# Two-layer graph attention block with residual addition and layer normalization

A Trainium2 kernel in raw Bass, and a series of changes to it. Each change is traced through the code, then its result is given.

The kernel runs a multi-head graph attention layer, an ELU, a single-head graph attention layer, a residual addition and a layer normalization over a batch of graphs. It is a software pipeline of `STEPS` steps, in which step `t` computes on graphs `t + 1` to `t - 6` at different stages; the first `LOOP0` steps and the last ones are unrolled, and the middle runs in a `Fori` loop of `BODY` steps. Each engine has its own instruction stream: the sync engine loads and stores pairs of graphs, the tensor engine makes products and transposes in PSUM, and the vector, scalar and GPSIMD engines split, normalize and copy. Several fp32 products are split into high and low `F32R` parts. The SBUF buffers of a graph's data have two, four or eight slots, and counting semaphores alone order the engines, both when data is made and when a slot is used again.

## The inputs

The reference program's inputs, by name, type and shape:

~~~text
x: float32 [64, 128, 256]
adj: int32 [64, 128, 128]
L0_gnn_W1: float32 [256, 512]
L0_gnn_att_src1: float32 [4, 128]
L0_gnn_att_dst1: float32 [4, 128]
L0_gnn_b1: float32 [512]
L0_gnn_W2: float32 [512, 256]
L0_gnn_att_src2: float32 [1, 256]
L0_gnn_att_dst2: float32 [1, 256]
L0_gnn_b2: float32 [256]
~~~

## The kernel

This version passes the check below.

~~~python
from contextlib import ExitStack
import concourse.bass as bass
from concourse import mybir
P = 128
ALU = mybir.AluOpType
ACT = mybir.ActivationFunctionType
AX = mybir.AxisListType
F32 = mybir.dt.float32
F32R = mybir.dt.float32r
BF16 = mybir.dt.bfloat16
I32 = mybir.dt.int32
NEG_SLOPE = 0.2
LN_EPS = 1e-5
MASKED = -(2.0 ** 100)
def gat_block_program(nc, x, xT, adj, W1, W1T, att1_cols, b1, W2, att2_b2, out):
    PAIRS, N, PAIR, D = x.shape
    B = PAIRS * PAIR
    F, H, _ = att1_cols.shape
    HF = H * F
    DO = W2.shape[1]
    assert N == P and F == P and D % P == 0 and DO == D
    KC = D // P
    HG = 2
    HH = H // HG
    GW = HH * F + 2 * HH
    NS = 2 * H
    SPLIT = 3
    Q = 32
    assert SPLIT * H <= Q
    SRC, TGT, TGT_POS = DO, DO + 1, DO + 2
    W2C = DO + 4
    POS = 1 / NEG_SLOPE - 1
    RING = 8
    BODY = 2 * RING
    EARLY = H - 1
    LAST = 6
    ctx = ExitStack()
    with ctx:
        def sb(name, shape, dt=F32):
            return ctx.enter_context(nc.sbuf_tensor(name, shape, dt))
        def psum(name, shape, dt=F32):
            return ctx.enter_context(nc.psum_tensor(name, shape, dt))
        def sem(name):
            return ctx.enter_context(nc.semaphore(name))
        w1 = sb("w1", [P, KC, HG, HH * F])
        w1_hi = sb("w1_hi", [P, KC, HG, GW], F32R)
        w1_lo = sb("w1_lo", [P, KC, HG, GW], F32R)
        w1T = sb("w1T", [P, H, KC, P])
        w2 = sb("w2", [P, H, W2C])
        w2_hi = sb("w2_hi", [P, H, W2C], F32R)
        w2_lo = sb("w2_lo", [P, H, W2C], F32R)
        bias1 = sb("bias1", [P, HG, HH * F])
        bias2 = sb("bias2", [P, W2C])
        att1 = sb("att1", [P, H, 2])
        b1_all = sb("b1_all", [P, HG, HH * F])
        att2_all = sb("att2_all", [P, 3, DO])
        prod2 = sb("prod2", [P, 3, H, DO])
        ones_r = sb("ones_r", [P, P], F32R)
        ident_r = sb("ident_r", [P, P], F32R)
        ones = sb("ones", [P, P])
        ident = sb("ident", [P, P])
        ident_bf = sb("ident_bf", [P, P], BF16)
        mask_ident = sb("mask_ident", [P, H, P], BF16)
        edge_limit = sb("edge_limit", [P, P])
        part_of = sb("part_of", [2 * Q, H])
        any_part = sb("any_part", [Q, 1])
        src_of = sb("src_of", [Q, H, P], BF16)
        minus_half = sb("minus_half", [P, 1])
        ln_eps = sb("ln_eps", [P, 1])
        zeros = sb("zeros", [P, NS])
        minus_one = sb("minus_one", [P, 1])
        x_sb = sb("x_sb", [P, RING, D])
        xT_sb = sb("xT_sb", [P, RING, KC, P])
        adj_sb = sb("adj_sb", [P, RING, P], I32)
        no_edge = sb("no_edge", [P, RING, P], BF16)
        xT_hi = sb("xT_hi", [P, 2, KC, P], F32R)
        xT_lo = sb("xT_lo", [P, 2, KC, P], F32R)
        xl = sb("xl", [P, 4, HG, GW])
        parts = sb("parts", [P, 2, P // Q, Q], BF16)
        rest = sb("rest", [P, 2, NS])
        src_rows = sb("src_rows", [Q, 2, P], BF16)
        pair_left = sb("pair_left", [2 * Q, 2, P], BF16)
        pair_right = sb("pair_right", [2 * Q, 2, H, P], BF16)
        pos1 = sb("pos1", [P, 2, H, P])
        neg_lrelu1 = sb("neg_lrelu1", [P, 2, H, P])
        negmax1 = sb("negmax1", [P, 2, H])
        prob1 = sb("prob1", [P, 2, H, P])
        den1 = sb("den1", [P, 2, H])
        rden1 = sb("rden1", [P, 2, H])
        attn1 = sb("attn1", [P, 2, H, P])
        attn1T = sb("attn1T", [P, 2, H, P])
        expu = sb("expu", [P, 2, H, P])
        hT = sb("hT", [P, 2, H, P])
        hT_hi = sb("hT_hi", [P, 2, H, P], F32R)
        hT_lo = sb("hT_lo", [P, 2, H, P], F32R)
        xl2 = sb("xl2", [P, 2, W2C])
        src2_hi = sb("src2_hi", [P, 2, 1], F32R)
        src2_lo = sb("src2_lo", [P, 2, 1], F32R)
        score2 = sb("score2", [P, 2, P])
        pos2 = sb("pos2", [P, 2, P])
        neg_lrelu2 = sb("neg_lrelu2", [P, 2, P])
        negmax2 = sb("negmax2", [P, 2])
        prob2 = sb("prob2", [P, 2, P])
        den2 = sb("den2", [P, 2])
        rden2 = sb("rden2", [P, 2])
        prob2T = sb("prob2T", [P, 2, P])
        resid = sb("resid", [P, 2, D])
        stats = sb("stats", [P, 2, 6])
        meanvar = sb("meanvar", [P, 2, 2])
        vareps = sb("vareps", [P, 2])
        rstd = sb("rstd", [P, 2])
        y_sb = sb("y_sb", [P, 4, D])
        ps_small = psum("ps_small", [P, 512])
        ps_xl = psum("ps_xl", [P, HG, 512])
        ps_z1 = psum("ps_z1", [P, H, P])
        ps_pT = psum("ps_pT", [P, H, P])
        ps_u = psum("ps_u", [P, H, P])
        ps_xl2 = psum("ps_xl2", [P, 512])
        ps_l2 = psum("ps_l2", [P, 512])
        ps_z2 = ps_small[:, 0:P]
        ps_rows = ps_small[:, 0:P].bitcast(BF16)[:, 0:P]
        ps_p2T = ps_l2[:, 0:P]
        ps_u2 = ps_l2[:, 0:DO]
        ps_w1_scores = ps_l2[:, 0:KC * NS].rearrange("p (c j n) -> p c j n", c=KC, j=HG)
        w1_in = sem("w1_in")
        w1T_in = sem("w1T_in")
        b1_in = sem("b1_in")
        w2_in = sem("w2_in")
        consts_ready = sem("consts_ready")
        mask_ident_ready = sem("mask_ident_ready")
        w1_hi_ready = sem("w1_hi_ready")
        w1_ready = sem("w1_ready")
        w1_scores_made = sem("w1_scores_made")
        w2_scores_ready = sem("w2_scores_ready")
        w2_hi_ready = sem("w2_hi_ready")
        w2_ready = sem("w2_ready")
        colsum_made = sem("colsum_made")
        bias2_ready = sem("bias2_ready")
        setup_step = sem("setup_step")
        x_in = [sem(f"x_in{k}") for k in range(RING // PAIR)]
        xT_in = [sem(f"xT_in{k}") for k in range(RING // PAIR)]
        adj_in = [sem(f"adj_in{k}") for k in range(RING // PAIR)]
        y_out = [sem(f"y_out{k}") for k in range(2)]
        xl_made = sem("xl_made")
        rows_made = sem("rows_made")
        z1_made = sem("z1_made")
        pT_made = sem("pT_made")
        u_made = sem("u_made")
        xl2_made = sem("xl2_made")
        z2_made = sem("z2_made")
        p2T_made = sem("p2T_made")
        u2_made = sem("u2_made")
        pos1_done = sem("pos1_done")
        prob1_done = sem("prob1_done")
        attn1T_done = sem("attn1T_done")
        rows_done = sem("rows_done")
        expu_done = sem("expu_done")
        h_hi_done = sem("h_hi_done")
        score2_done = sem("score2_done")
        prob2_done = sem("prob2_done")
        prob2T_done = sem("prob2T_done")
        mask_done = sem("mask_done")
        x_hi_done = sem("x_hi_done")
        scores_done = sem("scores_done")
        xl_done = sem("xl_done")
        src_pairs_done = sem("src_pairs_done")
        max1_done = sem("max1_done")
        rden1_done = sem("rden1_done")
        hT_done = sem("hT_done")
        scores2_done = sem("scores2_done")
        src2_done = sem("src2_done")
        xl2_done = sem("xl2_done")
        max2_done = sem("max2_done")
        rden2_done = sem("rden2_done")
        resid_done = sem("resid_done")
        stats_done = sem("stats_done")
        meanvar_done = sem("meanvar_done")
        y_done = sem("y_done")
        rest_done = sem("rest_done")
        mid_done = sem("mid_done")
        parts_done = sem("parts_done")
        attn1_done = sem("attn1_done")
        x_lo_done = sem("x_lo_done")
        h_lo_done = sem("h_lo_done")
        vareps_done = sem("vareps_done")
        rstd_done = sem("rstd_done")
        STEPS = B + LAST
        LOOP0 = LAST + 4
        LOOPS = (B - 2 * PAIR - LOOP0) // BODY
        LOOP1 = LOOP0 + LOOPS * BODY
        def run_steps(eng, step):
            for t in range(LOOP0):
                step(0, t)
            with eng.Fori(0, LOOPS, 1) as i:
                for k in range(LOOP0, LOOP0 + BODY):
                    step(i, k)
            for t in range(LOOP1, STEPS):
                step(0, t)
        def live(t, lag):
            return not isinstance(t, int) or 0 <= t - lag < B
        def begun(t, lag):
            return not isinstance(t, int) or t >= lag
        block = ctx.enter_context(nc.Block())
        @block.sync
        def _(sp):
            def pair_of(ap, q):
                if isinstance(q, int):
                    return ap[q]
                return ap[bass.ds(q, 1)].rearrange("q n k d -> (q n) k d")
            def load_xT(q, k):
                slot = k % (RING // PAIR)
                if k * PAIR >= RING:
                    sp.wait_ge(x_lo_done, q * PAIR + PAIR - RING)
                sp.dma_start(xT_sb[:, slot * PAIR:slot * PAIR + PAIR].rearrange("p g c n -> p g (c n)"),
                             pair_of(xT, q)).then_inc(xT_in[slot], 16)
            def load_adj(q, k):
                slot = k % (RING // PAIR)
                if k * PAIR >= RING:
                    sp.wait_ge(mask_done, q * PAIR + PAIR - RING)
                sp.dma_start(adj_sb[:, slot * PAIR:slot * PAIR + PAIR, :], pair_of(adj, q)).then_inc(adj_in[slot], 16)
            def load_x(q, k):
                slot = k % (RING // PAIR)
                if k * PAIR >= RING:
                    sp.wait_ge(resid_done, q * PAIR + PAIR - RING)
                sp.dma_start(x_sb[:, slot * PAIR:slot * PAIR + PAIR, :], pair_of(x, q)).then_inc(x_in[slot], 16)
            def step(i, k):
                t = BODY * i + k
                q = BODY // PAIR * i
                if k % PAIR == 0 and live(t, -2 * PAIR):
                    load_xT(q + k // PAIR + 2, k // PAIR + 2)
                    load_adj(q + k // PAIR + 2, k // PAIR + 2)
                if k % PAIR == 0 and live(t, 0):
                    load_x(q + k // PAIR, k // PAIR)
                if (k - LAST) % PAIR == PAIR - 1 and live(t, LAST):
                    slot = (k - LAST) // PAIR % 2
                    sp.wait_ge(y_done, t - LAST + 1)
                    sp.dma_start(pair_of(out, q + (k - LAST) // PAIR),
                                 y_sb[:, slot * PAIR:slot * PAIR + PAIR, :]).then_inc(y_out[slot], 16)
            sp.dma_start(w1T[:].rearrange("p h c k -> p (h c k)"), W1T).then_inc(w1T_in, 16)
            load_xT(0, 0)
            load_adj(0, 0)
            sp.dma_start(w2[:, :, 0:DO], W2.rearrange("(h p) n -> p h n", p=P)).then_inc(w2_in, 16)
            load_xT(1, 1)
            load_adj(1, 1)
            run_steps(sp, step)
            for s in y_out:
                sp.wait_ge(s, 16 * (PAIRS // 2))
        @block.gpsimd
        def _(pool):
            nc.gpsimd.memset(ones[:], 1.0).then_inc(consts_ready, 1)
            nc.gpsimd.memset(edge_limit[:], 0.0).then_inc(consts_ready, 1)
            pool.wait_ge(consts_ready, 2)
            nc.gpsimd.affine_select(out=ident[:], in_=ones[:], compare_op=ALU.is_equal, fill=0.0, base=0,
                                    pattern=[[-1, P]], channel_multiplier=1).then_inc(consts_ready, 1)
            nc.gpsimd.affine_select(out=edge_limit[:], in_=edge_limit[:], compare_op=ALU.not_equal, fill=-3e38, base=0,
                                    pattern=[[-1, P]], channel_multiplier=1).then_inc(consts_ready, 1)
            nc.gpsimd.memset(minus_half[:], -0.5).then_inc(consts_ready, 1)
            nc.gpsimd.memset(minus_one[:], -1.0).then_inc(consts_ready, 1)
            nc.gpsimd.memset(ln_eps[:], LN_EPS).then_inc(consts_ready, 1)
            nc.gpsimd.memset(zeros[:], 0.0).then_inc(consts_ready, 1)
            nc.gpsimd.memset(parts[:], 0.0).then_inc(consts_ready, 1)
            nc.gpsimd.memset(w2[:, :, TGT_POS + 1:W2C], 0.0).then_inc(consts_ready, 1)
            pool.wait_ge(consts_ready, 10)
            pool.wait_ge(w1_hi_ready, 1)
            nc.gpsimd.tensor_tensor(w1_lo[:, KC - 1, HG - 1, 0:HH * F], w1[:, KC - 1, HG - 1],
                                    w1_hi[:, KC - 1, HG - 1, 0:HH * F].bitcast(F32), ALU.subtract).then_inc(w1_ready, 1)
            def split_x(i, k):
                t = BODY * i + k
                if begun(t, 2):
                    pool.wait_ge(xl_made, t - 1)
                pool.wait_ge(x_hi_done, t + 1)
                nc.gpsimd.tensor_tensor(xT_lo[:, k % 2], xT_sb[:, k % RING], xT_hi[:, k % 2].bitcast(F32),
                                        ALU.subtract).then_inc(x_lo_done, 1)
            def step(i, k):
                t = BODY * i + k
                if live(t, 0):
                    by_group = lambda ap: ap.rearrange("p (j s h) -> p j s h", j=HG, s=2)
                    b = k % 2
                    score = xl[:, k % 4, :, HH * F:GW].rearrange("p j (s h) -> p j s h", s=2)
                    hi, mid, lo = (parts[:, b, 0:2, p * H:(p + 1) * H].rearrange("p s (j h) -> p j s h", j=HG) for p in range(SPLIT))
                    no_shift, rst = by_group(zeros[:]), by_group(rest[:, b, :])
                    pool.wait_ge(scores_done, t + 1)
                    nc.gpsimd.tensor_tensor(rst, score, hi, ALU.subtract).then_inc(rest_done, 1)
                    pool.wait_ge(rest_done, t + 1)
                    nc.gpsimd.tensor_tensor(mid, rst, no_shift, ALU.add).then_inc(mid_done, 1)
                    pool.wait_ge(mid_done, t + 1)
                    nc.gpsimd.tensor_tensor(lo, rst, mid, ALU.subtract).then_inc(parts_done, 1)
                if live(t, 1):
                    b = (k - 1) % 2
                    pool.wait_ge(rden1_done, t)
                    if begun(t, 3):
                        pool.wait_ge(pT_made, t - 2)
                    nc.gpsimd.tensor_tensor(attn1[:, b], prob1[:, b],
                                            rden1[:, b, :].unsqueeze(2).broadcast_to([P, H, P]),
                                            ALU.mult).then_inc(attn1_done, 1)
                if live(t, -1):
                    split_x(i, k + 1)
                if t_is(t, 0):
                    pool.wait_ge(w2_hi_ready, 1)
                    layer2_low(slice(0, DO))
                    pool.wait_ge(w2_hi_ready, 2)
                    layer2_low(slice(DO, W2C))
                if live(t, 0):
                    deviation(i, k)
                    split_h(i, k)
                else:
                    split_h(i, k)
                    deviation(i, k)
            def deviation(i, k):
                t = BODY * i + k
                if live(t, 5):
                    b = (k - 5) % 2
                    pool.wait_ge(meanvar_done, t - 4)
                    nc.gpsimd.tensor_tensor(vareps[:, b:b + 1], meanvar[:, b, 1:2], ln_eps[:], ALU.add).then_inc(vareps_done, 1)
                    pool.wait_ge(vareps_done, t - 4)
                    if begun(t, 7):
                        pool.wait_ge(y_done, t - 6)
                    nc.gpsimd.tensor_tensor(rstd[:, b:b + 1], vareps[:, b:b + 1], minus_half[:],
                                            ALU.pow).then_inc(rstd_done, 1)
            def split_h(i, k):
                t = BODY * i + k
                if live(t, 2):
                    b = (k - 2) % 2
                    if begun(t, 4):
                        pool.wait_ge(xl2_made, t - 3)
                    pool.wait_ge(h_hi_done, t - 1)
                    nc.gpsimd.tensor_tensor(hT_lo[:, b], hT[:, b], hT_hi[:, b].bitcast(F32), ALU.subtract).then_inc(h_lo_done, 1)
            def layer2_low(columns):
                nc.gpsimd.tensor_tensor(w2_lo[:, :, columns], w2[:, :, columns], w2_hi[:, :, columns].bitcast(F32),
                                        ALU.subtract).then_inc(w2_ready, 1)
            split_x(0, 0)
            run_steps(pool, step)
        @block.scalar
        def _(act):
            act.dma_start(att1[:], att1_cols).then_inc(w1T_in, 16)
            act.dma_start(w1[:].rearrange("p c j n -> p c (j n)"), W1.rearrange("(c p) n -> p c n", p=P)).then_inc(w1_in, 16)
            act.dma_start(b1_all[:].rearrange("p j n -> p (j n)"), b1.partition_broadcast(P)).then_inc(b1_in, 16)
            act.dma_start(att2_all[:].rearrange("p v n -> p (v n)"),
                          att2_b2.partition_broadcast(P)).then_inc(w2_in, 16)
            act.wait_ge(consts_ready, 10)
            nc.scalar.mul(mask_ident[:], ident[:].unsqueeze(1).broadcast_to([P, H, P]), MASKED).then_inc(mask_ident_ready, 1)
            def step(i, k):
                t = BODY * i + k
                if live(t, 0):
                    b = k % 2
                    act.wait_ge(rows_made, t + 1)
                    if begun(t, 2):
                        act.wait_ge(z1_made, t - 1)
                        act.wait_ge(src_pairs_done, t - 1)
                    nc.scalar.copy(src_rows[:, b], ps_rows[0:Q]).then_inc(rows_done, 1)
                    nc.scalar.copy(pair_left[Q:2 * Q, b], ps_rows[Q:2 * Q]).then_inc(rows_done, 1)
                if live(t, 2):
                    b = (k - 2) % 2
                    act.wait_ge(u_made, t - 1)
                    if begun(t, 4):
                        act.wait_ge(hT_done, t - 3)
                    nc.scalar.activation(expu[:, b], ps_u[:, :, :], ACT.Exp, bias=minus_one[:, 0:1]).then_inc(expu_done, 1)
                if live(t, 4):
                    b = (k - 4) % 2
                    act.wait_ge(p2T_made, t - 3)
                    if begun(t, 6):
                        act.wait_ge(u2_made, t - 5)
                    nc.scalar.copy(prob2T[:, b], ps_p2T).then_inc(prob2T_done, 1)
                if live(t, 0):
                    b = k % 2
                    act.wait_ge(z1_made, t + 1)
                    if begun(t, 2):
                        act.wait_ge(max1_done, t - 1)
                    nc.scalar.activation(pos1[:, b], ps_z1[:, :, :], ACT.Relu, scale=POS).then_inc(pos1_done, 1)
                if t_is(t, 0):
                    act.wait_ge(w2_scores_ready, 3 * H)
                    nc.scalar.copy(w2_hi[:, :, DO:W2C], w2[:, :, DO:W2C]).then_inc(w2_hi_ready, 1)
                if live(t, 2):
                    b = (k - 2) % 2
                    act.wait_ge(hT_done, t - 1)
                    if begun(t, 4):
                        act.wait_ge(xl2_made, t - 3)
                    nc.scalar.copy(hT_hi[:, b], hT[:, b]).then_inc(h_hi_done, 1)
                if live(t, 0):
                    pairs2_out(i, k)
                    attn1T_out(i, k)
                else:
                    attn1T_out(i, k)
                    pairs2_out(i, k)
                if live(t, 0):
                    b = k % 2
                    act.wait_ge(max1_done, t + 1)
                    if begun(t, 2):
                        act.wait_ge(attn1_done, t - 1)
                    for h in range(H // 2):
                        exp_head(b, h)
                if live(t, 3):
                    b = (k - 3) % 2
                    act.wait_ge(max2_done, t - 2)
                    if begun(t, 5):
                        act.wait_ge(p2T_made, t - 4)
                        act.wait_ge(rden2_done, t - 4)
                    nc.scalar.activation(prob2[:, b], neg_lrelu2[:, b], ACT.Exp, scale=-1.0, bias=negmax2[:, b:b + 1],
                                         accum_out=den2[:, b:b + 1]).then_inc(prob2_done, 1)
                if live(t, 0):
                    for h in range(H // 2, H):
                        last = exp_head(k % 2, h)
                    last.then_inc(prob1_done, 1)
            def pairs2_out(i, k):
                t = BODY * i + k
                if live(t, 3):
                    b = (k - 3) % 2
                    act.wait_ge(z2_made, t - 2)
                    if begun(t, 5):
                        act.wait_ge(max2_done, t - 4)
                    nc.scalar.activation(score2[:, b], ps_z2, ACT.Identity, bias=xl2[:, b, TGT:TGT + 1])
                    nc.scalar.activation(pos2[:, b], ps_z2, ACT.Relu, scale=POS,
                                         bias=xl2[:, b, TGT_POS:TGT_POS + 1]).then_inc(score2_done, 1)
            def attn1T_out(i, k):
                t = BODY * i + k
                if live(t, 1):
                    b = (k - 1) % 2
                    act.wait_ge(pT_made, t)
                    if begun(t, 3):
                        act.wait_ge(u_made, t - 2)
                    nc.scalar.copy(attn1T[:, b], ps_pT[:, :, :]).then_inc(attn1T_done, 1)
            def exp_head(b, h):
                return nc.scalar.activation(prob1[:, b, h], neg_lrelu1[:, b, h], ACT.Exp, scale=-1.0, bias=negmax1[:, b, h:h + 1],
                                            accum_out=den1[:, b, h:h + 1])
            act.wait_ge(w2_in, 16 * 2)
            nc.scalar.copy(w2_hi[:, :, 0:DO], w2[:, :, 0:DO]).then_inc(w2_hi_ready, 1)
            run_steps(act, step)
        @block.vector
        def _(dve):
            done = [0]
            def settle(last):
                done[0] += 1
                last.then_inc(setup_step, 1)
                dve.wait_ge(setup_step, done[0])
            def high_x(i, k):
                t = BODY * i + k
                dve.wait_ge(xT_in[k // PAIR % (RING // PAIR)], 16 * (BODY // RING * i + k // RING + 1))
                if begun(t, 2):
                    dve.wait_ge(xl_made, t - 1)
                nc.vector.tensor_copy(xT_hi[:, k % 2], xT_sb[:, k % RING]).then_inc(x_hi_done, 1)
            def layer2_scores(column):
                for h in range(H):
                    nc.vector.tensor_tensor_reduce(prod2[:, column - DO, h], w2[:, h, 0:DO], att2_all[:, int(column > SRC)],
                                                   POS if column == TGT_POS else 1.0, 0.0, ALU.mult, ALU.add,
                                                   w2[:, h, column:column + 1]).then_inc(w2_scores_ready, 1)
            def layer2_bias():
                dve.wait_ge(colsum_made, 1)
                nc.vector.tensor_tensor(bias2[:, 0:DO], att2_all[:, 2], ps_xl2[:, 0:DO], ALU.subtract).then_inc(bias2_ready, 1)
                nc.vector.tensor_scalar(bias2[:, DO:W2C], ps_xl2[:, DO:W2C], -1.0, None, ALU.mult).then_inc(bias2_ready, 1)
                dve.wait_ge(bias2_ready, 2)
            def step(i, k):
                t = BODY * i + k
                if live(t, 0):
                    dve.wait_ge(xl_made, t + 1)
                    if begun(t, 4):
                        dve.wait_ge(u_made, t - 3)
                    if begun(t, 4):
                        dve.wait_ge(parts_done, t - 3)
                    if begun(t, 2):
                        dve.wait_ge(rows_made, t - 1)
                    score = ps_xl[:, :, HH * F:GW]
                    nc.vector.tensor_copy(parts[:, k % 2, 0:2, 0:H].rearrange("p s (j h) -> p j s h", j=HG),
                                          score.rearrange("p j (s h) -> p j s h", s=2))
                    nc.vector.tensor_copy(xl[:, k % 4, :, HH * F:GW], score).then_inc(scores_done, 1)
                    nc.vector.tensor_tensor(xl[:, k % 4, :, 0:HH * F], ps_xl[:, :, 0:HH * F], bias1[:], ALU.add).then_inc(xl_done, 1)
                if live(t, -1):
                    high_x(i, k + 1)
                if live(t, 6):
                    b, slot = (k - 6) % 2, (k - 6) % 4
                    dve.wait_ge(rstd_done, t - 5)
                    if begun(t, 10):
                        dve.wait_ge(y_out[slot // PAIR], 16 * (BODY // 4 * i + (k - 6) // 4))
                    nc.vector.tensor_scalar(y_sb[:, slot, :], resid[:, b, :], meanvar[:, b, 0:1], rstd[:, b:b + 1],
                                            ALU.subtract, ALU.mult).then_inc(y_done, 1)
                if live(t, -1):
                    make_mask(i, k + 1)
                if live(t, 1):
                    b = (k - 1) % 2
                    dve.wait_ge(prob1_done, t)
                    if begun(t, 3):
                        dve.wait_ge(attn1_done, t - 2)
                    nc.vector.reciprocal(rden1[:, b], den1[:, b]).then_inc(rden1_done, 1)
                if live(t, 0):
                    b = k % 2
                    dve.wait_ge(rows_done, 2 * t + 1)
                    if begun(t, 2):
                        dve.wait_ge(z1_made, t - 1)
                    nc.vector.tensor_tensor(pair_right[0:Q, b], src_rows[:, b].unsqueeze(1).broadcast_to([Q, H, P]), src_of[:],
                                            ALU.mult).then_inc(src_pairs_done, 1)
                if t_is(t, 0):
                    layer2_scores(TGT)
                    layer2_scores(TGT_POS)
                if live(t, 5):
                    b = (k - 5) % 2
                    dve.wait_ge(resid_done, t - 4)
                    nc.vector.bn_stats(stats[:, b], resid[:, b]).then_inc(stats_done, 1)
                if t_is(t, 1):
                    layer2_bias()
                if live(t, 2):
                    b = (k - 2) % 2
                    dve.wait_ge(expu_done, t - 1)
                    if begun(t, 4):
                        dve.wait_ge(h_lo_done, t - 3)
                    nc.vector.scalar_tensor_tensor(hT[:, b], expu[:, b], 1.0, ps_u[:, :, :], ALU.min, ALU.max).then_inc(hT_done, 1)
                if live(t, 5):
                    dve.wait_ge(stats_done, t - 4)
                if live(t, 3):
                    b = (k - 3) % 2
                    dve.wait_ge(xl2_made, t - 2)
                    if begun(t, 5):
                        dve.wait_ge(z2_made, t - 4)
                        dve.wait_ge(u2_made, t - 4)
                        dve.wait_ge(score2_done, t - 4)
                    nc.vector.tensor_tensor(src2_hi[:, b], ps_xl2[:, SRC:SRC + 1], bias2[:, SRC:SRC + 1], ALU.add)
                    nc.vector.tensor_tensor(xl2[:, b, DO:W2C], ps_xl2[:, DO:W2C], bias2[:, DO:W2C], ALU.add).then_inc(scores2_done, 1)
                if live(t, 5):
                    b = (k - 5) % 2
                    nc.vector.bn_aggr(meanvar[:, b], stats[:, b]).then_inc(meanvar_done, 1)
                if live(t, 3):
                    b = (k - 3) % 2
                    dve.wait_ge(scores2_done, t - 2)
                    nc.vector.tensor_tensor(src2_lo[:, b], xl2[:, b, SRC:SRC + 1], src2_hi[:, b].bitcast(F32),
                                            ALU.subtract).then_inc(src2_done, 1)
                    nc.vector.tensor_tensor(xl2[:, b, 0:DO], ps_xl2[:, 0:DO], bias2[:, 0:DO], ALU.add).then_inc(xl2_done, 1)
                if live(t, 0):
                    dve.wait_ge(pos1_done, t + 1)
                    if begun(t, 2):
                        dve.wait_ge(prob1_done, t - 1)
                if live(t, 4):
                    b = (k - 4) % 2
                    dve.wait_ge(prob2_done, t - 3)
                    nc.vector.reciprocal(rden2[:, b:b + 1], den2[:, b:b + 1]).then_inc(rden2_done, 1)
                if live(t, 0):
                    b = k % 2
                    for h in range(H):
                        last = nc.vector.tensor_tensor_reduce(neg_lrelu1[:, b, h], ps_z1[:, h, :], pos1[:, b, h], -NEG_SLOPE, 3e38, ALU.add,
                                                              ALU.min, negmax1[:, b, h:h + 1])
                    last.then_inc(max1_done, 1)
                if live(t, 3):
                    dve.wait_ge(score2_done, t - 2)
                    if begun(t, 5):
                        dve.wait_ge(prob2_done, t - 4)
                if live(t, 4):
                    b = (k - 4) % 2
                    dve.wait_ge(x_in[(k - 4) // PAIR % (RING // PAIR)], 16 * (BODY // RING * i + (k - 4) // RING + 1))
                    dve.wait_ge(rden2_done, t - 3)
                    dve.wait_ge(u2_made, t - 3)
                    if begun(t, 6):
                        dve.wait_ge(y_done, t - 5)
                    nc.vector.scalar_tensor_tensor(resid[:, b], ps_u2, rden2[:, b:b + 1], x_sb[:, (k - 4) % RING],
                                                   ALU.mult, ALU.add).then_inc(resid_done, 1)
                if live(t, 3):
                    b = (k - 3) % 2
                    nc.vector.tensor_tensor_reduce(neg_lrelu2[:, b], score2[:, b], pos2[:, b], -NEG_SLOPE, 3e38, ALU.add, ALU.min,
                                                   negmax2[:, b:b + 1]).then_inc(max2_done, 1)
            def make_mask(i, k):
                t = BODY * i + k
                slot = k % RING
                dve.wait_ge(adj_in[slot // PAIR], 16 * (BODY // RING * i + k // RING + 1))
                if begun(t, RING):
                    dve.wait_ge(z2_made, t + 1 - RING)
                nc.vector.tensor_tensor(no_edge[:, slot], adj_sb[:, slot], edge_limit[:], ALU.is_le).then_inc(mask_done, 1)
            dve.wait_ge(consts_ready, 10)
            nc.vector.tensor_copy(ident_bf[:], ident[:])
            nc.vector.tensor_copy(ones_r[:], ones[:])
            nc.vector.tensor_copy(ident_r[:], ident[:])
            for s in range(2):
                settle(nc.vector.tensor_reduce(part_of[s * Q:(s + 1) * Q], ident[s * Q:(s + 1) * Q, s * Q:s * Q + SPLIT * H]
                                               .rearrange("r (p h) -> r h p", h=H), AX.X, ALU.add))
            nc.vector.tensor_copy(src_of[:], part_of[0:Q].unsqueeze(2).broadcast_to([Q, H, P]))
            settle(nc.vector.tensor_reduce(any_part[:], part_of[0:Q], AX.X, ALU.add))
            for b in range(2):
                nc.vector.tensor_copy(pair_left[0:Q, b], any_part[:].broadcast_to([Q, P]))
                nc.vector.tensor_copy(pair_right[Q:2 * Q, b], part_of[Q:2 * Q].unsqueeze(2).broadcast_to([Q, H, P]))
            high_x(0, 0)
            dve.wait_ge(w1_in, 16)
            for c in reversed(range(KC)):
                nc.vector.tensor_copy(w1_hi[:, c, :, 0:HH * F], w1[:, c]).then_inc(w1_hi_ready, 1)
            def low_w1(c, groups):
                return nc.vector.tensor_tensor(w1_lo[:, c, groups, 0:HH * F], w1[:, c, groups],
                                               w1_hi[:, c, groups, 0:HH * F].bitcast(F32), ALU.subtract)
            dve.wait_ge(w1_hi_ready, KC)
            low_w1(KC - 1, slice(0, HG - 1))
            dve.wait_ge(w1_scores_made, 1)
            nc.vector.tensor_copy(w1_hi[:, :, :, HH * F:GW], ps_w1_scores).then_inc(w1_hi_ready, 1)
            for c in range(KC - 1):
                last = low_w1(c, slice(0, HG))
            last.then_inc(w1_ready, 1)
            dve.wait_ge(w1_hi_ready, KC + 1)
            nc.vector.tensor_tensor(w1_lo[:, :, :, HH * F:GW], ps_w1_scores, w1_hi[:, :, :, HH * F:GW].bitcast(F32),
                                    ALU.subtract).then_inc(w1_ready, 1)
            dve.wait_ge(b1_in, 16)
            settle(nc.vector.tensor_scalar(bias1[:], b1_all[:], 1.0, None, ALU.add))
            make_mask(0, 0)
            dve.wait_ge(w2_in, 16 * 2)
            layer2_scores(SRC)
            run_steps(dve, step)
        @block.tensor
        def _(pe):
            def step(i, k):
                t = BODY * i + k
                if live(t, 0):
                    pe.wait_ge(x_hi_done, t + 1)
                    if begun(t, 1):
                        pe.wait_ge(xl_done, t)
                    if t_is(t, 0):
                        pe.wait_ge(w1_hi_ready, KC + 1)
                    product1(xT_hi[:, k % 2], w1_hi, first=True)
                    pe.wait_ge(x_lo_done, t + 1)
                    product1(xT_lo[:, k % 2], w1_hi)
                    if t_is(t, 0):
                        pe.wait_ge(w1_ready, 3)
                    product1(xT_hi[:, k % 2], w1_lo, final=True).then_inc(xl_made, 1)
                if t_is(t, 1):
                    layer2_column_sums()
                if live(t, 2):
                    b = (k - 2) % 2
                    pe.wait_ge(attn1T_done, t - 1)
                    if begun(t, 3):
                        pe.wait_ge(hT_done, t - 2)
                    for h in range(H):
                        j, hh = h // HH, h % HH
                        last = nc.tensor.matmul(ps_u[:, h, :], xl[:, (k - 2) % 4, j, hh * F:(hh + 1) * F], attn1T[:, b, h],
                                                start=True, stop=True)
                    last.then_inc(u_made, 1)
                if t_is(t, 3):
                    pe.wait_ge(bias2_ready, 2)
                if live(t, 3):
                    pe.wait_ge(h_hi_done, t - 2)
                    if begun(t, 4):
                        pe.wait_ge(xl2_done, t - 3)
                    product2((k - 3) % 2, 0, EARLY)
                if live(t, 4):
                    b = (k - 4) % 2
                    pe.wait_ge(prob2_done, t - 3)
                    if begun(t, 5):
                        pe.wait_ge(resid_done, t - 4)
                    nc.tensor.transpose(ps_p2T, prob2[:, b], ident[:]).then_inc(p2T_made, 1)
                if live(t, 0):
                    pe.wait_ge(parts_done, t + 1)
                    if begun(t, 4):
                        pe.wait_ge(score2_done, t - 3)
                    nc.tensor.transpose(ps_rows, parts[:, k % 2].rearrange("p s c -> p (s c)"), ident_bf[:]).then_inc(rows_made, 1)
                if live(t, 3):
                    product2((k - 3) % 2, EARLY, 2 * H)
                    pe.wait_ge(h_lo_done, t - 2)
                    product2((k - 3) % 2, 2 * H, 3 * H).then_inc(xl2_made, 1)
                if live(t, 0):
                    b = k % 2
                    if t_is(t, 0):
                        pe.wait_ge(mask_ident_ready, 1)
                    pe.wait_ge(mask_done, t + 1)
                    pe.wait_ge(rows_done, 2 * t + 2)
                    pe.wait_ge(src_pairs_done, t + 1)
                    if begun(t, 1):
                        pe.wait_ge(max1_done, t)
                    z = ps_z1[:].rearrange("p h d -> p (h d)")
                    nc.tensor.matmul(z, no_edge[:, k % RING], mask_ident[:].rearrange("p h d -> p (h d)"), start=True, stop=False)
                    nc.tensor.matmul(z, pair_left[:, b], pair_right[:, b].rearrange("p h d -> p (h d)"), start=False,
                                     stop=True).then_inc(z1_made, 1)
                if live(t, 4):
                    b = (k - 4) % 2
                    pe.wait_ge(xl2_done, t - 3)
                    pe.wait_ge(prob2T_done, t - 3)
                    nc.tensor.matmul(ps_u2, prob2T[:, b], xl2[:, b, 0:DO], start=True, stop=True).then_inc(u2_made, 1)
                if live(t, 1):
                    b = (k - 1) % 2
                    pe.wait_ge(attn1_done, t)
                    if begun(t, 2):
                        pe.wait_ge(attn1T_done, t - 1)
                    for h in range(H):
                        last = nc.tensor.transpose(ps_pT[:, h, :], attn1[:, b, h], ident[:])
                    last.then_inc(pT_made, 1)
                if live(t, 3):
                    b = (k - 3) % 2
                    pe.wait_ge(src2_done, t - 2)
                    if begun(t, 3) and live(t, 0):
                        pe.wait_ge(rows_done, 2 * t + 2)
                    if begun(t, 4):
                        pe.wait_ge(score2_done, t - 3)
                    nc.tensor.matmul(ps_z2, no_edge[:, (k - 3) % RING], mask_ident[:, 0, :], start=True, stop=False)
                    nc.tensor.matmul(ps_z2, src2_hi[:, b].broadcast_to([P, P]), ident_r[:], start=False, stop=False)
                    nc.tensor.matmul(ps_z2, src2_lo[:, b].broadcast_to([P, P]), ident_r[:], start=False, stop=True).then_inc(z2_made, 1)
            def product1(x_part, w_part, first=False, final=False):
                for j in range(HG):
                    for c in range(KC):
                        last = nc.tensor.matmul(ps_xl[:, j, 0:GW], x_part[:, c, :], w_part[:, c, j, :],
                                                start=(first and c == 0), stop=(final and c == KC - 1))
                return last
            def product2(b, begin, end):
                for m in range(begin, end):
                    h_part = hT_hi if m < 2 * H else hT_lo
                    w_part = w2_lo if H <= m < 2 * H else w2_hi
                    last = nc.tensor.matmul(ps_xl2[:, 0:W2C], h_part[:, b, m % H], w_part[:, m % H, :], start=(m == 0),
                                            stop=(m == 3 * H - 1))
                return last
            def layer2_column_sums():
                pe.wait_ge(w2_ready, 2)
                for h in range(H):
                    nc.tensor.matmul(ps_xl2[:, 0:W2C], ones_r[:], w2_hi[:, h, :], start=(h == 0), stop=False)
                    last = nc.tensor.matmul(ps_xl2[:, 0:W2C], ones_r[:], w2_lo[:, h, :], start=False, stop=(h == H - 1))
                last.then_inc(colsum_made, 1)
            pe.wait_ge(consts_ready, 10)
            pe.wait_ge(w1T_in, 16 * 2)
            by_head = ps_w1_scores.rearrange("p c j (s h) -> p c j h s", s=2)
            for c in range(KC):
                for h in range(H):
                    last = nc.tensor.matmul(by_head[:, c, h // HH, h % HH, :], w1T[:, h, c, :], att1[:, h, :], start=True, stop=True)
            last.then_inc(w1_scores_made, 1)
            run_steps(pe, step)
def t_is(t, number):
    return isinstance(t, int) and t == number
def kernel(**inputs):
    import numpy as _np
    import concourse.bacc as _bacc
    from concourse import mybir as _mybir
    from concourse.bass_utils import run_bass_kernel_spmd as _run
    nc = _bacc.Bacc("TRN2", target_bir_lowering=False, num_devices=1)
    x, adj = _np.asarray(inputs['x']), _np.asarray(inputs['adj'])
    B, N, D = x.shape
    laid = {
        'x': x.reshape(B // 2, 2, N, D).transpose(0, 2, 1, 3),
        'xT': x.reshape(B // 2, 2, N, D // P, P).transpose(0, 4, 1, 3, 2).reshape(B // 2, P, 2, -1),
        'adj': adj.reshape(B // 2, 2, N, N).transpose(0, 2, 1, 3),
    }
    W1, W2, H = inputs['L0_gnn_W1'], inputs['L0_gnn_W2'], inputs['L0_gnn_att_src1'].shape[0]
    columns = lambda names: _np.stack([_np.asarray(inputs[n]) for n in names], axis=-1)
    laid['W1'] = W1
    laid['W1T'] = W1.reshape(D, H, P).transpose(2, 1, 0).reshape(P, -1)
    laid['att1'] = columns(['L0_gnn_att_src1', 'L0_gnn_att_dst1']).transpose(1, 0, 2)
    laid['b1'] = inputs['L0_gnn_b1']
    laid['W2'] = W2
    laid['att2_b2'] = _np.concatenate([_np.asarray(inputs[n]).reshape(-1) for n in
                                       ('L0_gnn_att_src2', 'L0_gnn_att_dst2', 'L0_gnn_b2')])
    arrays, args = {}, []
    for name, a in laid.items():
        a = _np.ascontiguousarray(a)
        arrays[f"in_{name}_dram"] = a
        args.append(nc.dram_tensor(f"in_{name}_dram", a.shape, _mybir.dt.from_np(a.dtype), kind="ExternalInput").ap())
    args.append(nc.dram_tensor("out_0_dram", (B // 2, N, 2, D), _mybir.dt.float32, kind="ExternalOutput").ap())
    gat_block_program(nc, *args)
    r = _run(nc, [arrays], core_ids=[0])
    return r.results[0]["out_0_dram"].transpose(0, 2, 1, 3).reshape(B, N, D)
~~~

## The check

Each version is built for the chip and then run in the instruction-level simulator with its race detector on. The run must end, and the outputs must be finite and agree with the reference within bounds. A version can fail by a data race (a PSUM bank conflict among them), a semaphore race, a deadlock, NaN or inf, wrong values, a read of memory that it has not written, or a refusal by the build. The simulator fills memory that was never written with NaN and refuses most reads of bytes that still belong to an earlier tile.

## Change 1, to the kernel above

~~~diff
--- before.py
+++ after.py
@@ -673,14 +673,14 @@
                     last.then_inc(pT_made, 1)
                 if live(t, 3):
                     b = (k - 3) % 2
-                    pe.wait_ge(src2_done, t - 2)
+                    pe.wait_ge(xl2_done, t - 2)
                     if begun(t, 3) and live(t, 0):
                         pe.wait_ge(rows_done, 2 * t + 2)
                     if begun(t, 4):
                         pe.wait_ge(score2_done, t - 3)
                     nc.tensor.matmul(ps_z2, no_edge[:, (k - 3) % RING], mask_ident[:, 0, :], start=True, stop=False)
-                    nc.tensor.matmul(ps_z2, src2_hi[:, b].broadcast_to([P, P]), ident_r[:], start=False, stop=False)
-                    nc.tensor.matmul(ps_z2, src2_lo[:, b].broadcast_to([P, P]), ident_r[:], start=False, stop=True).then_inc(z2_made, 1)
+                    nc.tensor.matmul(ps_z2, xl2[:, b, DO:DO + 1].broadcast_to([P, P]), ident[:],
+                                     start=False, stop=True).then_inc(z2_made, 1)
             def product1(x_part, w_part, first=False, final=False):
                 for j in range(HG):
                     for c in range(KC):
@@ -700,7 +700,7 @@
                     nc.tensor.matmul(ps_xl2[:, 0:W2C], ones_r[:], w2_hi[:, h, :], start=(h == 0), stop=False)
                     last = nc.tensor.matmul(ps_xl2[:, 0:W2C], ones_r[:], w2_lo[:, h, :], start=False, stop=(h == H - 1))
                 last.then_inc(colsum_made, 1)
-            pe.wait_ge(consts_ready, 10)
+            pe.wait_ge(consts_ready, 9)
             pe.wait_ge(w1T_in, 16 * 2)
             by_head = ps_w1_scores.rearrange("p c j (s h) -> p c j h s", s=2)
             for c in range(KC):
~~~

The change replaces the `src2_hi` and `src2_lo` matmuls into `ps_z2` with one fp32 matmul of `xl2` column `DO` against `ident`, waits on `xl2_done` there, and lowers the tensor engine's `consts_ready` wait to 9. Two things are to be checked: whether column `DO` of `xl2` is written before that matmul and kept until `z2_made`, and whether nine increments cover the constants that engine reads.

In step t the vector engine writes `xl2[:, b, DO:W2C]` and increments `scores2_done`. It then passes `dve.wait_ge(scores2_done, t - 2)` before the write of `xl2[:, b, 0:DO]` that increments `xl2_done`. So `pe.wait_ge(xl2_done, t - 2)` means that column `DO` has landed. The slot is next written in step t + 2, behind the `z2_made` wait, whose value there is t - 2: the count this matmul's own increment brings. No vector wait stands between the `src2_done` and `xl2_done` instructions, so the new wait closes no circle.

The GPSIMD engine still makes ten increments of `consts_ready`, with `ident` third and the spare `w2` column tenth. In the Trainium skill's "GPSIMD Engine Reference", a core starts an instruction after its share of the one before, and completion needs all eight cores. Nine therefore means the first nine, `ident` among them. The tenth reaches the tensor engine through `w2_ready`: its second increment follows `w2_hi_ready` 2, and the scalar engine, which gives that, waited for 10.

Verdict: it passes the check.

Result: the version passed the check.

## Change 2, on top of change 1

~~~diff
--- before.py
+++ after.py
@@ -660,7 +660,6 @@
                                      stop=True).then_inc(z1_made, 1)
                 if live(t, 4):
                     b = (k - 4) % 2
-                    pe.wait_ge(xl2_done, t - 3)
                     pe.wait_ge(prob2T_done, t - 3)
                     nc.tensor.matmul(ps_u2, prob2T[:, b], xl2[:, b, 0:DO], start=True, stop=True).then_inc(u2_made, 1)
                 if live(t, 1):
@@ -700,7 +699,10 @@
                     nc.tensor.matmul(ps_xl2[:, 0:W2C], ones_r[:], w2_hi[:, h, :], start=(h == 0), stop=False)
                     last = nc.tensor.matmul(ps_xl2[:, 0:W2C], ones_r[:], w2_lo[:, h, :], start=False, stop=(h == H - 1))
                 last.then_inc(colsum_made, 1)
+            pe.wait_ge(mask_ident_ready, 1)
             pe.wait_ge(consts_ready, 9)
+            for _ in range(8):
+                nc.tensor.matmul(ps_u[:].rearrange("p h d -> p (h d)"), ident_bf[:], mask_ident[:].rearrange("p h d -> p (h d)"), start=True, stop=True)
             pe.wait_ge(w1T_in, 16 * 2)
             by_head = ps_w1_scores.rearrange("p c j (s h) -> p c j h s", s=2)
             for c in range(KC):
~~~

The change drops the `xl2_done` wait before the `ps_u2` matmul and adds eight start-up matmuls of `ident_bf` and `mask_ident` into `ps_u`, behind waits on `mask_ident_ready` and `consts_ready`. Two things are to be checked: whether an earlier tensor-engine wait orders the write of `xl2[:, b, 0:DO]` before the `ps_u2` matmul, and whether the writes of `ident_bf` and `mask_ident` are ordered before the start-up matmuls.

The `ps_u2` matmul in step t reads slot data of graph t - 4, whose `xl2_done` count is t - 3. In step t - 1 the tensor engine already passed `pe.wait_ge(xl2_done, t - 2)` ahead of the `ps_z2` group, which for that step is the same t - 3. The two conditions, `live(t - 1, 3)` and `live(t, 4)`, cover the same graphs, so the dropped wait was a repeat.

`mask_ident` is written by the scalar engine with an increment of `mask_ident_ready`, and the tensor engine waits for it. `ident_bf` is written by `nc.vector.tensor_copy(ident_bf[:], ident[:])`, which increments nothing and itself starts after `consts_ready` reaches 10. `consts_ready` is raised only by the GPSIMD engine and `mask_ident_ready` only by the scalar engine; the first wait on a vector engine semaphore, `x_hi_done`, comes later in `run_steps`. The eight matmuls can thus read `ident_bf` before or during its write: a race. On a chip the outputs would not suffer, since `start=True` matmuls overwrite all of `ps_u` before anything reads it.

Verdict: it fails with a data race.

Result: the version failed with a data race.

~~~text
RaceCondition: Single-core race (core 0)
READ(ident_bf) without proper synchronization with prior op WRITE(ident_bf) which is DVE instruction #1, but this READ is only synchronized with DVE instructions through #0.
Prior Instruction I-2194 : DVE TensorCopy wait:S[consts_ready]>=10 out=[dt.bfloat16@ident_bf_set:[[128, 128], [1, 128]]] in=[dt.float32@ident_set:[[128, 128], [1, 128]]] 
Current Instruction I-4083 :  PE Matmult wait:S[consts_ready]>=9 out=[dt.float32@ps_u_set:[[512, 128], [1, 512]]] in=[dt.bfloat16@mask_ident_set:[[512, 128], [1, 512]], dt.bfloat16@ident_bf_set:[[128, 128], [1, 128]]] start_tensor_calc=True stop_tensor_calc=True tile_size=(128, 128) tile_position=(0, 0) 
~~~

## Change 3, to the kernel above

~~~diff
--- before.py
+++ after.py
@@ -337,7 +337,7 @@
             act.dma_start(b1_all[:].rearrange("p j n -> p (j n)"), b1.partition_broadcast(P)).then_inc(b1_in, 16)
             act.dma_start(att2_all[:].rearrange("p v n -> p (v n)"),
                           att2_b2.partition_broadcast(P)).then_inc(w2_in, 16)
-            act.wait_ge(consts_ready, 10)
+            act.wait_ge(consts_ready, 9)
             nc.scalar.mul(mask_ident[:], ident[:].unsqueeze(1).broadcast_to([P, H, P]), MASKED).then_inc(mask_ident_ready, 1)
             def step(i, k):
                 t = BODY * i + k
~~~

The change lowers the scalar engine's wait on `consts_ready` from 10 to 9, while the GPSIMD engine still makes ten increments. Two things are to be checked: whether the memset of the spare `w2` column is ordered before the scalar engine's copy into `w2_hi[:, :, DO:W2C]`, and whether the value 9 guarantees that `ident` and `minus_one` are written before the scalar engine reads them.

The spare column is `w2[:, :, TGT_POS + 1:W2C]`, index `DO + 3`, and its memset makes the tenth increment of `consts_ready`. The vector engine still begins with `dve.wait_ge(consts_ready, 10)`, and all `3 * H` increments of `w2_scores_ready` come from its `layer2_scores` calls after that wait. The scalar engine passes `act.wait_ge(w2_scores_ready, 3 * H)` before it copies `w2[:, :, DO:W2C]`. The memset is ordered before the copy through the vector engine.

Besides that column, the scalar engine reads two constants made by the GPSIMD engine: `ident` for `mask_ident`, and `minus_one` as the bias of `expu`. Their increments are the third and the sixth. By the Trainium skill's "GPSIMD Engine Reference", each core takes up an instruction only after its share of the previous one, and an instruction completes when all eight cores are done, so increments arrive in program order. A value of 9 leaves out only the tenth. Ten increments are still made, so the waits for 10 on the other engines are met as well.

Verdict: it passes the check.

Result: the version passed the check.
